# A change to a kernel

A Trainium2 kernel in raw Bass. Each change is traced through the code before it is run; then its result is given, and at the end why.

## The inputs

The reference program's inputs, by name, type and shape:

~~~text
L0_attn_x: float32 [16, 256, 128]
L0_attn_W_in: float32 [128, 512]
L0_attn_conv_w: float32 [4, 1, 256]
L0_attn_conv_b: float32 [256]
L0_attn_W_x: float32 [256, 96]
L0_attn_W_dt: float32 [64, 256]
L0_attn_b_dt: float32 [256]
L0_attn_A_log: float32 [256, 16]
L0_attn_D: float32 [256]
L0_attn_W_out: float32 [256, 128]
L0_ffn_gate_w: float32 [128, 64]
L0_ffn_gate_b: float32 [64]
L0_ffn_w1: float32 [64, 128, 512]
L0_ffn_b1: float32 [64, 512]
L0_ffn_w2: float32 [64, 512, 128]
L0_ffn_b2: float32 [64, 128]
~~~

## The kernel

This version passes the check below. Parts that the changes do not touch are left out, as marked.

~~~python
import concourse.bass as bass
from concourse import mybir
from contextlib import ExitStack
FP = mybir.dt.float32
BF = mybir.dt.bfloat16
I32 = mybir.dt.int32
U32 = mybir.dt.uint32
ALU = mybir.AluOpType
ACT = mybir.ActivationFunctionType
P = 128
T = 4096
D = 128
NI = T // P
E = 64
CAP = 64
H = 512
HC = H // P
K = 3
PAIRS = E // 2
RING = 8
ROUNDS = PAIRS // RING
BS, SEQ = 16, 256
C2 = 2
NS = 16
DTR = 64
KC = 4
CH = 512
NQ = T // CH
EPS = 1e-5
PIECES = [(0, 4), (4, 8), (8, 16), (16, 24), (24, 32)]
OUT_PIECES = [(0, 8), (8, 16), (16, 24), (24, 28), (28, 32)]
PIECE = [next(q for q, (i0, i1) in enumerate(PIECES) if i0 <= 4 * g < i1) for g in range(8)]
class Sems:
    def __init__(self, ctx, nc, prefix):
        self._c, self._nc, self._p, self._d = ctx, nc, prefix, {}
    def again(self, use, totals):
        return Use(self, use, totals)
    def __call__(self, name):
        if name not in self._d:
            self._d[name] = self._c.enter_context(self._nc.semaphore(f"{self._p}_{name}"))
        return self._d[name]
class Use:
    def __init__(self, sems, use, totals):
        self._s, self._u, self._t = sems, use, totals
    def __call__(self, name):
        return self._s(name)
    def at(self, name, value):
        return self._s(name), self._u * self._t[name] + value
LN_TOTALS = dict(stats=NI, meanvar=NI, rstd=13, normed=24, normed_act=8, transposed=8, xT=8)
MOE_TOTALS = dict(logits=4, m8=NI, ix8=NI, ixf=1, mdiff=1, gexp=1, gs=3, V=K, marks=2, mask=2, before=1, offset=1,
                  prefix=1, picked=7, WH=K, WL=1, WL_pool=K - 1, place=K, code=1, code_sb=1, slotcode=1, decode=10, xn_stored=16,
                  zeroed=16 * K, x_psum=PAIRS, xt=PAIRS, h_psum=PAIRS, hs=PAIRS, ht_psum=PAIRS, hb=PAIRS,
                  hT=PAIRS, y_psum=PAIRS, yo=PAIRS, gdiag=K * NI // 4 * 3, sum=8, x=8, x4=K * 8)
def macaron(nc, x_in, W_in, conv_w, conv_b, W_x, W_dt, b_dt, A_log, D_w, W_out,
            gate_w, gate_b, w1, b1, w2, b2, out):
    ctx = ExitStack()
    with ctx:
        def sb(name, shape, dt=FP):
            return ctx.enter_context(nc.sbuf_tensor(name, shape, dt))
        xn_dram = [nc.dram_tensor(f"xn_dram{f}", [T, D], FP).ap() for f in range(2)]
        y_dram = [nc.dram_tensor(f"y_dram{f}", [K * T, D], FP).ap() for f in range(2)]
        X = sb("X", [P, NI, D])
        R1 = sb("R1", [P, 4096])
        R2 = sb("R2", [P, 4096])
        BIG = sb("BIG", [P, 32768])
        ident = sb("ident", [P, P])
        zeros = sb("zeros", [P, 512])
        gw = sb("gw", [P, E])
        gb = sb("gb", [1, E])
        b1T = sb("b1T", [P, PAIRS * HC * 2])
        Win = sb("Win", [P, 2 * C2 * P])
        vrow = sb("vrow", [8, C2 * P])
        vcol = sb("vcol", [P, C2, 8])
        Wx = sb("Wx", [P, C2, DTR + 2 * NS])
        diagD = sb("diagD", [P, C2, P])
        Wdt = sb("Wdt", [DTR, C2 * P])
        Wout = sb("Wout", [P, C2, D])
        An = sb("An", [P, C2, NS])
        sel = sb("sel", [P, 2 * NS], BF)
        state_more = sb("state_more", [P, 2, C2 * CH])
        stack = sb("stack", [P, T], BF)
        st = sb("st", [P, NI, 6])
        mv = sb("mv", [P, NI, 2])
        rstd = sb("rstd", [P, NI])
        rs = sb("rs", [P, 3, NI])
        nmr = sb("nmr", [P, NI])
        gate = sb("gate", [P, NI, K])
        gsum = sb("gsum", [P, NI])
        low = sb("low", [P, K, NI], BF)
        high = sb("high", [P, 1])
        earlier = sb("earlier", [P, P], BF)
        diag_m = sb("diag_m", [P, P], BF)
        ones = sb("ones", [P, E], BF)
        one = sb("one", [1, P])
        ixb = sb("ixb", [P, K, NI], BF)
        ci = sb("ci", [P, PAIRS], I32)
        gtmp = sb("gtmp", [P, 1])
        tok_idx = sb("tok_idx", [P, PAIRS], I32)
        row_idx = sb("row_idx", [P, PAIRS], I32)
        small = stack[:, :].bitcast(FP)
        rows = small[0:E, 0:H]
        m8 = small[:, 640:896].rearrange("p (i k) -> p i k", k=8)
        ix8 = small[:, 896:1152].bitcast(U32).rearrange("p (i k) -> p i k", k=8)
        code_sb = small[:, 1152:1152 + CAP]
        rf = small[:, 1280:1280 + 5 * PAIRS].rearrange("p (m j) -> p m j", m=5)
        XN = R1[:, :].rearrange("p (i d) -> p i d", d=D)
        XT = R2[:, :]
        wbuf = [BIG[:, 2048 * s:2048 * s + 2048] for s in range(RING)]
        wbuf += [R1[:, 2048:4096], state_more[:, :, :].rearrange("p u n -> p (u n)")]
        w1s = [w[:, 0:1024].rearrange("p (a h) -> p a h", a=2) for w in wbuf]
        w2s = [w[:, 1024:2048].rearrange("p (a c d) -> p a c d", a=2, c=HC) for w in wbuf]
        B0 = 2048 * RING
        V = R2[:, 0:3072].bitcast(BF).rearrange("p (k e i) -> p k e i", k=K, i=NI)
        mask = R2[:, 3072:4096].bitcast(BF).rearrange("p (e i) -> p e i", i=NI)
        marks = BIG[:, B0:B0 + 1024].bitcast(BF).rearrange("p (e i) -> p e i", i=NI)
        prefix = BIG[:, B0 + 1024:B0 + 2048].bitcast(BF).rearrange("p (e i) -> p e i", i=NI)
        W = BIG[:, B0 + 2048:B0 + 8192].bitcast(BF)\
            .rearrange("p (k w e i) -> p k w e i", k=K, w=2, i=NI)
        B1 = B0 + 8192
        picked = BIG[:, B1:B1 + 3072].bitcast(BF).rearrange("p (k e i) -> p k e i", k=K, i=NI)
        hs = [BIG[:, B1 + 512 * u:B1 + 512 * u + 512] for u in range(2)]
        hb = [BIG[:, B1 + 1024 + 512 * u:B1 + 1536 + 512 * u] for u in range(2)]
        hT = [BIG[:, B1 + 2048 + 512 * u:B1 + 2560 + 512 * u].rearrange("p (c n) -> p c n", c=HC)
              for u in range(2)]
        xt = [BIG[:, B1 + 3072 + 128 * u:B1 + 3200 + 128 * u] for u in range(2)]
        yo = [BIG[:, B1 + 3328 + 128 * s:B1 + 3456 + 128 * s] for s in range(RING)]
        b2s = [BIG[0:1, B1 + 4352 + 256 * s:B1 + 4608 + 256 * s].rearrange("o (a d) -> o a d", a=2)
               for s in range(RING)]
        B2 = B1 + 4352 + 256 * RING
        iotaE = BIG[:, B2:B2 + 1024].bitcast(BF).rearrange("p (e i) -> p e i", i=NI)
        place = [BIG[:, c:c + 1024].bitcast(BF).rearrange("p (n i) -> p n i", i=NI)
                 for c in (B0, B0 + 1024, B1 + 3072)]
        assert B2 + 1024 <= 32768
        xg = [R1[:, 128 * s:128 * s + 128] for s in range(RING)]
        gdiag = [R2[:, :], BIG[:, B0:B0 + 4096], BIG[:, B0 + 4096:B0 + 8192]]
        YK = BIG[:, 0:K * 4096].rearrange("p (k i d) -> p k i d", k=K, d=D)
        DT, DTU, HH, SG = [BIG[:, 8192 * m:8192 * m + 8192].rearrange("p (h t) -> p h t", h=C2)
                           for m in range(4)]
        cv = BIG[:, 4200:4200 + 2 * C2 * CH].rearrange("p (u h t) -> p u h t", u=2, h=C2)
        ts = R1[0:DTR, 0:2 * CH].rearrange("p (u t) -> p u t", u=2)
        bcr = R1[32:64, 1024:2048].rearrange("p (u t) -> p u t", u=2)
        dA = R1[:, 0:2048].rearrange("p (u h b t) -> p u h b t", u=2, h=C2, b=2)
        prod = R2[:, 0:2048].rearrange("p (u h t) -> p u h t", u=2, h=C2)
        Cs = R2[:, 2048:3072].rearrange("p (u t) -> p u t", u=2)
        AHEAD = 4
        CRED = 2
        ps = ctx.enter_context(nc.psum_tensor("ps", [P, 8, 512], FP))
        L = ps[:, 0:4, :].rearrange("p g (k e) -> p (g k) e", e=E)
        state = [R1[:, 2048:3072], R1[:, 3072:4096], state_more[:, 0, :], state_more[:, 1, :]]
        G = Sems(ctx, nc, "g")
        M = Sems(ctx, nc, "m")
        moe_sems, ln_sems = Sems(ctx, nc, "e"), Sems(ctx, nc, "l")
        F = [moe_sems.again(n, MOE_TOTALS) for n in range(2)]
        LNS = [ln_sems.again(n, LN_TOTALS) for n in range(3)]
        w1v = w1.rearrange("(a j) d h -> j d a h", a=2)
        b2v = b2.rearrange("(a j) d -> j a d", a=2)
        w2v = w2.rearrange("(a j) (p c) d -> j p a (c d)", a=2, c=HC)
        def ln_vector(e, S, before_stats=None):
            for g in range(9):
                for i in range(4 * g, 4 * g + 4) if g < 8 else ():
                    if before_stats:
                        before_stats(i)
                    nc.vector.bn_stats(st[:, i, :], X[:, i, :]).then_inc(S("stats"), 1)
                for i in range(4 * g - 4, 4 * g) if g else ():
                    e.wait_ge(*S.at("stats", i + 1))
                    nc.vector.bn_aggr(mv[:, i, :], st[:, i, :]).then_inc(S("meanvar"), 1)
            n = 0
            def step(instruction):
                nonlocal n
                n += 1
                instruction.then_inc(S("rstd"), 1)
                e.wait_ge(*S.at("rstd", n))
            v, y, z = rs[:, 0, :], rs[:, 1, :], rs[:, 2, :]
            e.wait_ge(*S.at("meanvar", NI))
            step(nc.vector.tensor_scalar(v, mv[:, :, 1], EPS, None, ALU.add))
            step(nc.vector.tensor_single_scalar(z.bitcast(I32), v.bitcast(I32), 1, ALU.arith_shift_right))
            step(nc.vector.tensor_scalar(rstd[:, :].bitcast(I32), z.bitcast(I32), -1.0, float(0x5F3759DF),
                                         ALU.mult, ALU.add))
            for k in range(3):
                step(nc.vector.tensor_tensor(y, rstd[:, :], rstd[:, :], ALU.mult))
                step(nc.vector.scalar_tensor_tensor(out=z, in0=y, scalar=-0.5, in1=v, op0=ALU.mult, op1=ALU.mult))
                step(nc.vector.scalar_tensor_tensor(out=rstd[:, :], in0=z, scalar=1.5, in1=rstd[:, :],
                                                    op0=ALU.add, op1=ALU.mult))
            step(nc.vector.scalar_tensor_tensor(out=nmr[:, :], in0=mv[:, :, 0], scalar=-1.0, in1=rstd[:, :],
                                                op0=ALU.mult, op1=ALU.mult))
            for i in range(NI):
                if i % 4 < 3:
                    nc.vector.tensor_scalar(XN[:, i, :], X[:, i, :], mv[:, i, 0:1], rstd[:, i:i + 1],
                                            ALU.subtract, ALU.mult).then_inc(S("normed"), 1)
        def ln_scalar(e, S):
            e.wait_ge(*S.at("rstd", LN_TOTALS["rstd"]))
            for i in range(3, NI, 4):
                nc.scalar.activation(XN[:, i, :], X[:, i, :], ACT.Identity, bias=nmr[:, i:i + 1],
                                     scale=rstd[:, i:i + 1]).then_inc(S("normed_act"), 1)
        def ln_transpose(e, S, g):
            e.wait_ge(*S.at("normed", 3 * g + 3))
            e.wait_ge(*S.at("normed_act", g + 1))
            if g >= 4:
                e.wait_ge(*S.at("xT", g - 3))
            for k in range(4):
                last = nc.tensor.transpose(ps[:, 4 + g % 4, k * P:(k + 1) * P], XN[:, 4 * g + k, :], ident[:, :])
            last.then_inc(S("transposed"), 1)
        def ln_copy(e, S, g, in_time_order):
            e.wait_ge(*S.at("transposed", g + 1))
            src = ps[:, 4 + g % 4, :].rearrange("d (k p) -> d k p", k=4)
            if in_time_order:
                dst = XT.rearrange("d (p i) -> d i p", i=NI)[:, 4 * g:4 * g + 4, :]
            else:
                dst = XT.rearrange("d (i p) -> d i p", i=NI)[:, 4 * g:4 * g + 4, :]
            nc.scalar.activation(dst, src, ACT.Copy).then_inc(S("xT"), 1)
        EARLY = (2, 3)
        def weights(name, f, r, s):
            if type(r) is int and r == ROUNDS - 1 and s in EARLY:
                b = RING + EARLY.index(s)
                return b, G(f"{name}_{b}"), 16 * (f + 1)
            loads = ROUNDS - (s in EARLY)
            return s, G(f"{name}_{s}"), 16 * (loads * f + r + 1)
        def moe_sync(e, S, f):
            def load_w1(r, s):
                b, loaded, _ = weights("w1", f, r, s)
                e.dma_start(w1s[b], w1v[bass.ds(RING * r + s, 1)].rearrange("o d a h -> (o d) a h"))\
                    .then_inc(loaded, 16)
            def load_w2(r, s):
                b, loaded, _ = weights("w2", f, r, s)
                e.dma_start(wbuf[b][:, 1024:2048].rearrange("p (a h) -> p a h", a=2),
                            w2v[bass.ds(RING * r + s, 1)].rearrange("o p a h -> (o p) a h")).then_inc(loaded, 16)
            def load_b2(r, s):
                e.dma_start(b2s[s], b2v[bass.ds(RING * r + s, 1)]).then_inc(G(f"b2_{s}"), 16)
            def reload_w1(j, s, r):
                if not (type(r) is int and r == ROUNDS - 1 and s in EARLY):
                    e.wait_ge(*S.at("h_psum", j - RING + 1))
                    load_w1(r, s)
            def reload_w2(j, s, r):
                e.wait_ge(*S.at("y_psum", j - RING + 1))
                load_b2(r, s)
                if not (type(r) is int and r == ROUNDS - 1 and s in EARLY):
                    load_w2(r, s)
# ... lines 238 to 243 left out
            load_w2(last, EARLY[1])
            e.wait_ge(*S.at("xn_stored", 16))
            e.wait_ge(*LNS[2 * f].at("transposed", 8))
            load_w1(last, EARLY[0])
# ... lines 248 to 254 left out
            pipeline(e, RING, ROUNDS, [(2, reload_w1), (0, reload_w2)], 1)
            e.wait_ge(*S.at("y_psum", PAIRS))
            for s in range(RING):
                e.wait_ge(G(f"scattered{s}"), 16 * ROUNDS * (f + 1))
# ... lines 259 to 262 left out
        def moe_scalar(e, S, LS, f):
# ... lines 264 to 266 left out
            if f == 0:
                e.wait_ge(G("code"), 5)
            for k in range(K):
                e.wait_ge(*S.at("V", k + 1))
                nc.scalar.activation(W[:, k, 0], V[:, k], ACT.Copy, scale=high[:, 0:1]).then_inc(S("WH"), 1)
            e.wait_ge(*S.at("mdiff", 1))
            nc.scalar.activation(gate[:, :, :], gate[:, :, :], ACT.Exp).then_inc(S("gexp"), 1)
            def xt_copy(j, s, r):
                e.wait_ge(*S.at("x_psum", j + 1))
                if not (type(j) is int and j < 2):
                    e.wait_ge(*S.at("h_psum", j - 1))
                nc.scalar.activation(xt[s % 2], ps[:, 7 * (s % 2), 0:P], ACT.Copy).then_inc(S("xt"), 1)
            def gelu(j, s, r):
                e.wait_ge(*S.at("hb", j + 1))
                if not (type(j) is int and j < 2):
                    e.wait_ge(*S.at("y_psum", j - 1))
                nc.scalar.activation(hT[s % 2].rearrange("p c n -> p (c n)"), hb[s % 2], ACT.Gelu)\
                    .then_inc(S("hT"), 1)
            def gate_diagonals(j, s, r):
                if s % 4 == 3:
                    return
                for k in range(K):
                    nc.scalar.activation(gdiag[k][:, bass.ds(P * j, P)], ident[:, :], ACT.Copy,
                                         scale=gate[:, bass.ds(j, 1), k]).then_inc(S("gdiag"), 1)
# ... lines 291 to 296 left out
        def pipeline(e, ring, rounds, stages, start=0):
            def one(r):
                for s in range(ring):
                    for lead, do in stages:
                        j, slot, rr = ring * r + s + lead, (s + lead) % ring, r + (s + lead) // ring
                        if type(r) is int and not 0 <= j < ring * rounds:
                            continue
                        do(j, slot, rr)
            one(start)
            with e.Fori(start + 1, rounds - 1) as r:
                one(r)
            one(rounds - 1)
        def moe_tensor(e, S, LS, f):
            def logits(g):
                e.wait_ge(*LS.at("xT", 2 * g + 2))
                for k in range(8):
                    i = 8 * g + k
                    last = nc.tensor.matmul(ps[:, g, E * k:E * k + E], XT[:, i * P:i * P + P], gw[:, :],
                                            start=False, stop=(k == 7))
                last.then_inc(S("logits"), 1)
# ... lines 317 to 329 left out
            if f == 0:
                e.wait_ge(G("code"), 5)
            for i in range(NI):
                nc.tensor.matmul(ps[:, 4, 0:E], earlier[:, :], marks[:, :, i], start=(i == 0), stop=False)
            nc.tensor.matmul(ps[:, 4, 0:E], diag_m[:, :], ones[:, :], start=False, stop=True).then_inc(S("before"), 1)
            e.wait_ge(*S.at("WL", 1))
            for k in range(K):
                e.wait_ge(*S.at("WH", k + 1))
                if k:
                    e.wait_ge(*S.at("WL_pool", k))
                e.wait_ge(*S.at("place", k + 1))
                for i in range(NI):
                    last = nc.tensor.matmul(ps[:, 5, 0:CAP], W[:, k].rearrange("p w e i -> p i (w e)")[:, i, :],
                                            place[k][:, :, i], start=(k == 0 and i == 0),
                                            stop=(k == K - 1 and i == NI - 1))
            last.then_inc(S("code"), 1)
            e.wait_ge(*S.at("code_sb", 1))
            for a in range(2):
                last = nc.tensor.matmul(ps[a * CAP:(a + 1) * CAP, 6, 0:2 * PAIRS], code_sb[:, :],
                                        ident[:, :].rearrange("p (w a j) -> p a w j", w=2, a=2)[:, a],
                                        start=True, stop=True)
            last.then_inc(S("slotcode"), 1)
            def later(j):
                return not (type(j) is int and j < 2)
            def t_in(j, s, r):
                e.wait_ge(G(f"gathered{s}"), 16 * (ROUNDS * f + r + 1))
                if later(j):
                    e.wait_ge(*S.at("xt", j - 1))
                nc.tensor.transpose(ps[:, 7 * (s % 2), 0:P], xg[s], ident[:, :]).then_inc(S("x_psum"), 1)
            def mm1(j, s, r):
                e.wait_ge(*S.at("xt", j + 1))
                b, loaded, count = weights("w1", f, r, s)
                e.wait_ge(loaded, count)
                if later(j):
                    e.wait_ge(*S.at("hs", j - 1))
                for a in range(2):
                    last = nc.tensor.matmul(ps[a * CAP:(a + 1) * CAP, 1 + s % 2, :], xt[s % 2][:, a * CAP:(a + 1) * CAP],
                                            w1s[b][:, a, :], start=True, stop=True)
                last.then_inc(S("h_psum"), 1)
            def ht(j, s, r):
                e.wait_ge(*S.at("hs", j + 1))
                if later(j):
                    e.wait_ge(*S.at("hb", j - 1))
                for c in range(HC):
                    last = nc.tensor.transpose(ps[:, 3 + s % 2, c * P:(c + 1) * P],
                                               hs[s % 2].rearrange("n (p c) -> n c p", c=HC)[:, c, :], ident[:, :])
                last.then_inc(S("ht_psum"), 1)
# ... lines 377 to 381 left out
                    e.wait_ge(*S.at("yo", j - 1))
                e.wait_ge(G(f"b2_{s}"), 16 * (ROUNDS * f + r + 1))
                for a in range(2):
                    nc.tensor.matmul(ps[a * CAP:(a + 1) * CAP, 5 + s % 2, 0:D], one[:, 0:CAP], b2s[s][:, a, :],
                                     start=True, stop=False)
                for c in range(HC):
                    for a in range(2):
                        last = nc.tensor.matmul(ps[a * CAP:(a + 1) * CAP, 5 + s % 2, 0:D],
                                                hT[s % 2][:, c, a * CAP:(a + 1) * CAP], w2s[b][:, a, c, :],
                                                start=False, stop=(c == HC - 1))
                last.then_inc(S("y_psum"), 1)
            t_in(0, 0, 0)
            t_in(1, 1, 0)
            mm1(0, 0, 0)
            t_in(2, 2, 0)
            mm1(1, 1, 0)
            ht(0, 0, 0)
            pipeline(e, RING, ROUNDS, [(3, t_in), (2, mm1), (1, ht), (0, mm2)])
            e.wait_ge(*S.at("gdiag", MOE_TOTALS["gdiag"]))
            e.wait_ge(*S.at("yo", PAIRS))
            for g in range(8):
                e.wait_ge(G(f"yk{PIECE[g]}"), 16 * K * (f + 1))
                for i in range(4 * g, 4 * g + 3):
                    for k in range(K):
                        last = nc.tensor.matmul(ps[:, g, (i % 4) * P:(i % 4 + 1) * P],
                                                gdiag[k][:, P * i:P * i + P], YK[:, k, i, :],
                                                start=(k == 0), stop=(k == K - 1))
                last.then_inc(S("sum"), 1)
        def moe_vector(e, S, LS, f, before_stats=None):
            ln_vector(e, LS, before_stats)
            for g in range(5):
                for i in range(8 * g - 8, 8 * g) if g else ():
                    e.wait_ge(*S.at("m8", i + 1))
                    nc.vector.max_index(ix8[:, i, :], m8[:, i, :], L[:, i, :]).then_inc(S("ix8"), 1)
                for i in range(8 * g, 8 * g + 8) if g < 4 else ():
                    e.wait_ge(*S.at("logits", g + 1))
                    nc.vector.max(m8[:, i, :], L[:, i, :]).then_inc(S("m8"), 1)
            e.wait_ge(*S.at("ix8", NI))
            nc.vector.tensor_copy(ixb[:, :, :].rearrange("p k i -> p i k"), ix8[:, :, 0:K]).then_inc(S("ixf"), 1)
            nc.vector.tensor_tensor(gate[:, :, :], m8[:, :, 0:K], m8[:, :, 0:1].broadcast_to([P, NI, K]),
                                    ALU.subtract).then_inc(S("mdiff"), 1)
            e.wait_ge(*S.at("ixf", 1))
            e.wait_ge(G("code"), 5 + f)
            for k in range(K):
                nc.vector.tensor_tensor(V[:, k], iotaE, ixb[:, k, :].unsqueeze(1).broadcast_to([P, E, NI]),
                                        ALU.is_equal).then_inc(S("V"), 1)
            for k in range(1, K):
                e.wait_ge(*S.at("V", k + 1))
                if k > 1:
                    e.wait_ge(*S.at("marks", k - 1))
                nc.vector.tensor_tensor(marks, V[:, 0] if k == 1 else marks, V[:, k], ALU.add)\
                    .then_inc(S("marks"), 1)
            nc.vector.tensor_tensor(W[:, 0, 1], V[:, 0], low[:, 0, :].unsqueeze(1).broadcast_to([P, E, NI]),
                                    ALU.mult).then_inc(S("WL"), 1)
            e.wait_ge(*S.at("before", 1))
            nc.vector.scalar_tensor_tensor(out=marks[:, :, 0], in0=ps[:, 4, 0:E], scalar=float(2 * CAP),
                                           in1=marks[:, :, 0], op0=ALU.min, op1=ALU.add).then_inc(S("offset"), 1)
            e.wait_ge(*S.at("offset", 1))
            e.wait_ge(*S.at("mask", 2))
            nc.vector.tensor_tensor_scan(prefix.rearrange("p e i -> p (e i)"), mask.rearrange("p e i -> p (e i)"),
                                         marks.rearrange("p e i -> p (e i)"), 0.0, ALU.mult, ALU.add)\
                .then_inc(S("prefix"), 1)
            e.wait_ge(*S.at("prefix", 1))
            nc.vector.tensor_tensor(picked, V, prefix.unsqueeze(1).broadcast_to([P, K, E, NI]), ALU.mult)\
                .then_inc(S("picked"), 1)
            half = E // 2
            for n in range(6):
                e.wait_ge(*S.at("picked", n + 1))
                nc.vector.tensor_tensor(picked[:, :, 0:half], picked[:, :, 0:half], picked[:, :, half:2 * half],
                                        ALU.add).then_inc(S("picked"), 1)
                half //= 2
            e.wait_ge(*S.at("picked", 7))
            for k in range(K):
                nc.vector.tensor_tensor(place[k], iotaE, picked[:, k, 0:1, :].broadcast_to([P, CAP, NI]),
                                        ALU.is_equal).then_inc(S("place"), 1)
            e.wait_ge(*S.at("gexp", 1))
            nc.vector.reduce_sum(gsum[:, :], gate[:, :, :], axis=mybir.AxisListType.X).then_inc(S("gs"), 1)
            e.wait_ge(*S.at("gs", 1))
            nc.vector.reciprocal(gsum[:, :], gsum[:, :]).then_inc(S("gs"), 1)
            e.wait_ge(*S.at("gs", 2))
            nc.vector.scalar_tensor_tensor(out=gate[:, :, :], in0=gate[:, :, :], scalar=0.5,
                                           in1=gsum[:, :].unsqueeze(2).broadcast_to([P, NI, K]),
                                           op0=ALU.mult, op1=ALU.mult).then_inc(S("gs"), 1)
            n = 0
            def dec(instruction):
                nonlocal n
                n += 1
                instruction.then_inc(S("decode"), 1)
                e.wait_ge(*S.at("decode", n))
            high_part, low_part = ps[:, 6, 0:PAIRS], ps[:, 6, PAIRS:2 * PAIRS]
            k32, base, tok, row, empty = [rf[:, m, :] for m in range(5)]
            e.wait_ge(*S.at("code", 1))
            nc.vector.tensor_copy(code_sb[:, :], ps[:, 5, 0:CAP]).then_inc(S("code_sb"), 1)
            e.wait_ge(*S.at("slotcode", 1))
            dec(nc.vector.tensor_copy(ci[:, :], low_part))
            dec(nc.vector.tensor_single_scalar(ci[:, :], ci[:, :], 32 * K, ALU.bitwise_and))
            dec(nc.vector.tensor_copy(k32, ci[:, :]))
            dec(nc.vector.tensor_scalar(base, high_part, float(NI), float(-NI), ALU.mult, ALU.add))
            dec(nc.vector.tensor_tensor(base, base, low_part, ALU.add))
            dec(nc.vector.tensor_tensor(tok, base, k32, ALU.subtract))
            dec(nc.vector.tensor_scalar(tok_idx[:, :], tok, 0.0, None, ALU.max))
            nc.vector.tensor_scalar(empty, high_part, 0.0, float(2 * K * T), ALU.is_equal, ALU.mult)\
                .then_inc(S("decode"), 1)
            nc.vector.scalar_tensor_tensor(out=row, in0=k32, scalar=float(T // 32), in1=tok,
                                           op0=ALU.mult, op1=ALU.add).then_inc(S("decode"), 1)
            e.wait_ge(*S.at("decode", 9))
            nc.vector.tensor_tensor(row_idx[:, :], row, empty, ALU.add).then_inc(S("decode"), 1)
            def later(j):
                return not (type(j) is int and j < 2)
            def h_copy(j, s, r):
                e.wait_ge(*S.at("h_psum", j + 1))
                if later(j):
                    e.wait_ge(*S.at("ht_psum", j - 1))
                nc.vector.tensor_copy(hs[s % 2], ps[:, 1 + s % 2, :]).then_inc(S("hs"), 1)
            def bias1(j, s, r):
                e.wait_ge(*S.at("ht_psum", j + 1))
                if later(j):
                    e.wait_ge(*S.at("hT", j - 1))
                bias = b1T[:, bass.ds(2 * HC * j, 2 * HC)].unsqueeze(2).broadcast_to([P, 2 * HC, CAP])
                nc.vector.tensor_tensor(hb[s % 2].rearrange("p (c n) -> p c n", n=CAP),
                                        ps[:, 3 + s % 2, :].rearrange("p (c n) -> p c n", n=CAP), bias,
                                        ALU.add).then_inc(S("hb"), 1)
            def y_copy(j, s, r):
                e.wait_ge(*S.at("y_psum", j + 1))
                if f or not (type(r) is int and r == 0):
                    e.wait_ge(G(f"scattered{s}"), 16 * (ROUNDS * f + r))
                nc.vector.tensor_copy(yo[s], ps[:, 5 + s % 2, 0:D]).then_inc(S("yo"), 1)
            h_copy(0, 0, 0)
            h_copy(1, 1, 0)
            bias1(0, 0, 0)
            pipeline(e, RING, ROUNDS, [(2, h_copy), (1, bias1), (0, y_copy)])
        def moe_residual(e, S, f, g):
            i = 4 * g + 3
            e.wait_ge(G(f"yk{PIECE[g]}"), 16 * K * (f + 1))
            for k in range(K):
                if k:
                    e.wait_ge(*S.at("x4", K * g + k))
                nc.vector.scalar_tensor_tensor(out=X[:, i, :], in0=YK[:, k, i, :], scalar=gate[:, i, k:k + 1],
                                               in1=X[:, i, :], op0=ALU.mult, op1=ALU.add).then_inc(S("x4"), 1)
                if k == 0:
                    e.wait_ge(*S.at("sum", g + 1))
                    t = X[:, 4 * g:4 * g + 3, :].rearrange("p i d -> p (i d)")
                    nc.vector.tensor_tensor(t, t, ps[:, g, 0:3 * D], ALU.add).then_inc(S("x"), 1)
        def moe_residual_ahead(e, S, i):
            if i % 4 == 0:
                if i == 0:
                    moe_residual(e, S, 0, 0)
                if i + 4 < NI:
                    moe_residual(e, S, 0, i // 4 + 1)
                e.wait_ge(*S.at("x", i // 4 + 1))
                e.wait_ge(*S.at("x4", K * (i // 4 + 1)))
        def moe_pool(e, S, LS, f):
            e.wait_ge(*LS.at("normed", 24))
            e.wait_ge(*LS.at("normed_act", 8))
            e.dma_start(xn_dram[f].rearrange("(p i) d -> p (i d)", p=P), R1[:, :]).then_inc(S("xn_stored"), 16)
            e.wait_ge(*S.at("logits", 4))
            nc.gpsimd.memset(mask, 1.0).then_inc(S("mask"), 1)
            e.wait_ge(*S.at("mask", 1))
            nc.gpsimd.memset(mask[:, :, 0:1], 0.0).then_inc(S("mask"), 1)
            for k in range(1, K):
                e.wait_ge(*S.at("V", k + 1))
                nc.gpsimd.tensor_tensor(W[:, k, 1], V[:, k], low[:, k, :].unsqueeze(1).broadcast_to([P, E, NI]),
                                        ALU.mult).then_inc(S("WL_pool"), 1)
            e.wait_ge(*S.at("xn_stored", 16))
            e.wait_ge(*S.at("decode", 7))
            def gather(j):
                s = j % RING
                if j >= RING:
                    e.wait_ge(*S.at("x_psum", j - RING + 1))
                nc.gpsimd.indirect_dma_start(
                    xg[s], None, xn_dram[f], bass.IndirectOffsetOnAxis(tok_idx[:, j:j + 1].bitcast(U32), 0),
                    bounds_check=T - 1, oob_is_err=False).then_inc(G(f"gathered{s}"), 16)
            for j in range(RING):
                gather(j)
            e.wait_ge(*S.at("decode", 10))
            if f == 0:
                e.wait_ge(*S.at("zeroed", 16 * K))
            else:
                e.wait_ge(M("zeroed"), 16 * K)
            for j in range(PAIRS):
                s = j % RING
                e.wait_ge(*S.at("yo", j + 1))
                nc.gpsimd.indirect_dma_start(
                    y_dram[f], bass.IndirectOffsetOnAxis(row_idx[:, j:j + 1].bitcast(U32), 0), yo[s], None,
                    bounds_check=K * T - 1, oob_is_err=False).then_inc(G(f"scattered{s}"), 16)
                if j + RING < PAIRS:
                    gather(j + RING)
        def mamba_tensor(e):
            LS = LNS[1]
            e.wait_ge(*F[0].at("x", 8))
            for g in range(8):
                ln_transpose(e, LS, g)
            e.wait_ge(*LS.at("xT", 8))
            def raw(q, u, r):
                e.wait_ge(M("conv"), 2 * (q - 2 + CRED) + 2)
                for m in range(2):
                    last = nc.tensor.matmul(ps[:, 2 * u + m, :], Win[:, m * P:(m + 1) * P],
                                            XT[:, bass.ds(CH * q, CH)], start=True, stop=True)
                last.then_inc(M("raw_psum"), 1)
            def gates(q, u, r):
                e.wait_ge(M("sg"), q - 2 + CRED + 1)
                for m in range(2):
                    last = nc.tensor.matmul(ps[:, 4 + 2 * u + m, :], Win[:, (2 + m) * P:(3 + m) * P],
                                            XT[:, bass.ds(CH * q, CH)], start=True, stop=True)
                last.then_inc(M("gate_psum"), 1)
            pipeline(e, 2, NQ // 2, [(0, raw), (0, gates)])
            def x_proj(q, u, r):
                e.wait_ge(M("h"), q + 1 + CRED)
                e.wait_ge(M("ts"), q - 2 + CRED + 1)
                e.wait_ge(M("rest"), q - 2 + CRED + 1)
                for h in range(C2):
                    last = nc.tensor.matmul(ps[0:DTR + 2 * NS, u, :], Wx[:, h, :], HH[:, h, bass.ds(CH * q, CH)],
                                            start=(h == 0), stop=(h == C2 - 1))
                last.then_inc(M("x_psum"), 1)
            def dt_proj(q, u, r):
                e.wait_ge(M("ts"), q + 1 + CRED)
                e.wait_ge(M("z"), q - 2 + CRED + 1)
                for h in range(C2):
                    last = nc.tensor.matmul(ps[:, 2 + 2 * u + h, :], Wdt[:, h * P:(h + 1) * P], ts[:, u, :],
                                            start=True, stop=True)
                last.then_inc(M("dt_psum"), 1)
            e.wait_ge(M("conv"), 2 * (NQ - 1 + CRED))
            x_proj(0, 0, 0)
            x_proj(1, 1, 0)
            e.wait_ge(M("conv"), 2 * (NQ + CRED))
            e.wait_ge(M("sg"), NQ + CRED)
            pipeline(e, 2, NQ // 2, [(0, dt_proj), (2, x_proj)])
            e.wait_ge(M("z"), NQ + CRED)
            e.wait_ge(M("stack"), NQ + CRED)
            e.wait_ge(M("diagD"), C2)
            def spread_b(q, n):
                step = NS * q + n
                e.wait_ge(M("dbu"), step - 2 + CRED + 1)
                nc.tensor.matmul(ps[:, 2 * (n % 2), :], sel[0:96, n:n + 1].broadcast_to([96, P]), stack[0:96, bass.ds(CH * q, CH)],
                                 start=True, stop=True).then_inc(M("b_psum"), 1)
            def spread_c(q, n):
                step = NS * q + n
                e.wait_ge(M("cs"), step - 2 + CRED + 1)
                nc.tensor.matmul(ps[:, 1 + 2 * (n % 2), :], sel[0:96, NS + n:NS + n + 1].broadcast_to([96, P]), stack[0:96, bass.ds(CH * q, CH)],
                                 start=True, stop=True).then_inc(M("c_psum"), 1)
            def chunk(q, u, last_chunk):
                for n in range(NS):
                    for ahead, spread in ((3, spread_c), (4, spread_b)):
                        if n + ahead < NS:
                            spread(q, n + ahead)
                        elif not last_chunk:
                            spread(q + 1, n + ahead - NS)
                    if n == 0:
                        e.wait_ge(M("y"), q - 2 + CRED + 1)
                        for h in range(C2):
                            nc.tensor.matmul(ps[:, 4 + 2 * u + h, :], diagD[:, h, :], HH[:, h, bass.ds(CH * q, CH)],
                                             start=True, stop=False)
                    e.wait_ge(M("prod"), NS * q + n + 1 + AHEAD)
                    for h in range(C2):
                        last = nc.tensor.matmul(ps[:, 4 + 2 * u + h, :], ident[:, :], prod[:, n % 2, h, :],
                                                start=False, stop=(n == NS - 1))
                    last.then_inc(M("summed"), 1)
            for n in range(4):
                spread_b(0, n)
                if n < 3:
                    spread_c(0, n)
            with e.Fori(0, NQ // 2 - 1) as r:
                for u in range(2):
                    chunk(2 * r + u, u, False)
            for u in range(2):
# ... lines 647 to 657 left out
        def mamba_scalar(e):
            LS = LNS[1]
            def own_wait():
                e.sem_inc(M("held"), 1)
# ... lines 662 to 664 left out
            def last_tap(q, u, r):
                e.wait_ge(M("raw_psum"), q + 1)
                e.wait_ge(M("h"), q - 2 + CRED + 1)
                for h in range(C2):
                    last = nc.scalar.activation(cv[:, u, h, :], ps[:, 2 * u + h, :], ACT.Identity,
                                                bias=vcol[:, h, 4:5], scale=vcol[:, h, 3:4])
                last.then_inc(M("last_tap"), 1)
            def gate_silu(q, u, r):
                e.wait_ge(M("gate_psum"), q + 1)
                own_wait()
                nc.scalar.activation(SG[:, :, bass.ds(CH * q, CH)], ps[:, 4 + 2 * u:6 + 2 * u, :], ACT.Silu)\
                    .then_inc(M("sg"), 1)
            def h_silu(q, u, r):
                e.wait_ge(M("conv"), 2 * (q + 1 + CRED))
                own_wait()
                nc.scalar.activation(HH[:, :, bass.ds(CH * q, CH)], cv[:, u, :, :], ACT.Silu).then_inc(M("h"), 1)
# ... lines 681 to 683 left out
            def x_parts(q, u, r):
                e.wait_ge(M("x_psum"), q + 1)
                e.wait_ge(M("dt_psum"), q - 2 + CRED + 1)
                nc.scalar.activation(ts[:, u, :], ps[0:DTR, u, :], ACT.Copy).then_inc(M("ts"), 1)
                nc.scalar.activation(stack[0:32, bass.ds(CH * q, CH)], ps[DTR:DTR + 2 * NS, u, :], ACT.Copy)\
                    .then_inc(M("hi"), 1)
            def mid(q, u, r):
                e.wait_ge(M("rest"), q + 1 + CRED)
                own_wait()
                nc.scalar.activation(stack[32:64, bass.ds(CH * q, CH)], bcr[:, u, :], ACT.Copy).then_inc(M("mid"), 1)
            def exponential(q, u, r):
                e.wait_ge(M("minus_abs"), q + 1)
                own_wait()
                t = DTU[:, :, bass.ds(CH * q, CH)]
                nc.scalar.activation(t, t, ACT.Exp).then_inc(M("exp"), 1)
# ... lines 699 to 723 left out
        def mamba_vector(e):
            ln_vector(e, LNS[1], lambda i: moe_residual_ahead(e, F[0], i))
            def conv(q, u, r):
                e.wait_ge(M("last_tap"), q + 1)
                for k in range(KC - 1):
                    back = KC - 1 - k
                    for h in range(C2):
                        o = cv[:, u, h, :].rearrange("p (b t) -> p b t", b=2)[:, :, back:]
                        row = ps[:, 2 * u + h, :].rearrange("p (b t) -> p b t", b=2)[:, :, 0:SEQ - back]
                        if k:
                            e.wait_ge(M("tap"), 2 * C2 * q + C2 * (k - 1) + h + 1)
                        nc.vector.scalar_tensor_tensor(out=o, in0=row, scalar=vcol[:, h, k:k + 1], in1=o,
                                                       op0=ALU.mult, op1=ALU.add)\
                            .then_inc(M("tap" if k < KC - 2 else "conv"), 1)
            pipeline(e, 2, NQ // 2, [(0, conv)])
            def rest(q, u, r):
                e.wait_ge(M("hi"), q + 1)
                e.wait_ge(M("stack"), q - 2 + CRED + 1)
                nc.vector.tensor_tensor(bcr[:, u, :], ps[DTR:DTR + 2 * NS, u, :], stack[0:32, bass.ds(CH * q, CH)],
                                        ALU.subtract).then_inc(M("rest"), 1)
            def z(q, u, r):
                e.wait_ge(M("dt_psum"), q + 1 + CRED)
                for h in range(C2):
                    last = nc.vector.tensor_scalar(DT[:, h, bass.ds(CH * q, CH)], ps[:, 2 + 2 * u + h, :],
                                                   vcol[:, h, 5:6], None, ALU.add)
                last.then_inc(M("z"), 1)
            def minus_abs(q, u, r):
                e.wait_ge(M("z"), q + 1 + CRED)
                t = DT[:, :, bass.ds(CH * q, CH)]
                nc.vector.scalar_tensor_tensor(out=DTU[:, :, bass.ds(CH * q, CH)], in0=t, scalar=-1.0, in1=t,
                                               op0=ALU.mult, op1=ALU.min).then_inc(M("minus_abs"), 1)
            e.wait_ge(M("h"), NQ + CRED)
            rest(0, 0, 0)
# ... lines 757 to 759 left out
            def dt(q):
                e.wait_ge(M("ln"), q + 1)
                t = DT[:, :, bass.ds(CH * q, CH)]
                nc.vector.scalar_tensor_tensor(out=t, in0=t, scalar=0.0, in1=DTU[:, :, bass.ds(CH * q, CH)],
                                               op0=ALU.max, op1=ALU.add).then_inc(M("dt"), 1)
            def dtu(q):
                e.wait_ge(M("dt"), q + 1)
                nc.vector.tensor_tensor(DTU[:, :, bass.ds(CH * q, CH)], DT[:, :, bass.ds(CH * q, CH)],
                                        HH[:, :, bass.ds(CH * q, CH)], ALU.mult).then_inc(M("dtu"), 1)
            def y_out(q, u):
                e.wait_ge(M("summed"), NS * q + NS + CRED)
                t = SG[:, :, bass.ds(CH * q, CH)]
                nc.vector.tensor_tensor(t, ps[:, 4 + 2 * u:6 + 2 * u, :], t, ALU.mult).then_inc(M("y"), 1)
            def times_b(q, n):
                step = NS * q + n
                if n == 0:
                    e.wait_ge(M("dtu"), q + 1)
                e.wait_ge(M("b_psum"), step + 1)
                e.wait_ge(M("prod"), step - AHEAD + AHEAD + 1)
                nc.vector.tensor_tensor(state[n % AHEAD].rearrange("p (h t) -> p h t", h=C2),
                                        DTU[:, :, bass.ds(CH * q, CH)],
                                        ps[:, 2 * (n % 2), :].unsqueeze(1).broadcast_to([P, C2, CH]),
                                        ALU.mult).then_inc(M("dbu"), 1)
            def scan(q, n):
                step = NS * q + n
                e.wait_ge(M("dbu"), step + CRED + 1)
                e.wait_ge(M("dA"), 2 * step + 2)
                nc.vector.tensor_tensor_scan(state[n % AHEAD], dA[:, n % 2].rearrange("p h b t -> p (h b t)"),
                                             state[n % AHEAD], 0.0, ALU.mult, ALU.add).then_inc(M("scanned"), 1)
            def chunk(q, u, first, last, first_two=False):
                for n in range(NS):
                    if n < NS - 1:
                        times_b(q, n + 1)
                    elif not last:
                        times_b(q + 1, 0)
                    scan(q, n)
                    if n == 3 and not first:
                        y_out(q - 1, 1 - u)
                    if n == 9 and not first_two and not last:
                        dtu(q + 1)
# ... lines 800 to 811 left out
        def mamba_residual(e, i):
            def add(g):
                e.wait_ge(M("o_psum"), g + 1)
                t = X[:, 4 * g:4 * g + 4, :].rearrange("p i d -> p (i d)")
                nc.vector.tensor_tensor(t, t, ps[:, g % 2, :], ALU.add).then_inc(M("x"), 1)
            if i % 4 == 0:
                if i == 0:
                    add(0)
                if i + 4 < NI:
                    add(i // 4 + 1)
                e.wait_ge(M("x"), i // 4 + 1)
        def mamba_pool(e):
            def lo(q, u, r):
                e.wait_ge(M("mid"), q + 1)
                nc.gpsimd.tensor_tensor(stack[64:96, bass.ds(CH * q, CH)], bcr[:, u, :],
                                        stack[32:64, bass.ds(CH * q, CH)], ALU.subtract).then_inc(M("stack"), 1)
            lo(0, 0, 0)
            pipeline(e, 2, NQ // 2, [(1, lo)])
# ... lines 830 to 833 left out
            for q in range(3):
                e.wait_ge(M("dt"), q + 1)
                nc.gpsimd.tensor_tensor(DTU[:, :, CH * q:CH * q + CH], DT[:, :, CH * q:CH * q + CH],
                                        HH[:, :, CH * q:CH * q + CH], ALU.mult).then_inc(M("dtu"), 1)
            with e.Fori(0, NQ) as q:
                for n in range(NS):
# ... lines 840 to 843 left out
                    nc.gpsimd.tensor_tensor(prod[:, n % 2], state[n % AHEAD].rearrange("p (h t) -> p h t", h=C2),
                                            Cs[:, n % 2, :].unsqueeze(1).broadcast_to([P, C2, CH]),
                                            ALU.mult).then_inc(M("prod"), 1)
        block = ctx.enter_context(nc.Block())
        @block.sync
# ... lines 849 to 878 left out
        def _(e):
            def expert_numbers():
                nc.gpsimd.iota(iotaE, pattern=[[1, E], [0, NI]], base=0, channel_multiplier=0,
                               allow_small_or_imprecise_dtypes=True).then_inc(G("code"), 1)
            nc.gpsimd.memset(vrow[:, :], 0.0).then_inc(G("vrow0"), 1)
            nc.gpsimd.memset(ident[:, :], 0.0).then_inc(G("id0"), 1)
            nc.gpsimd.memset(zeros[:, :], 0.0).then_inc(G("zeros"), 1)
            e.wait_ge(G("id0"), 1)
            nc.gpsimd.affine_select(out=ident[:, :], in_=ident[:, :], compare_op=ALU.not_equal, fill=1.0, base=0,
                                    pattern=[[-1, P]], channel_multiplier=1).then_inc(G("ident"), 1)
            expert_numbers()
            nc.gpsimd.iota(low[:, :, :], pattern=[[32, K], [1, NI]], base=0, channel_multiplier=0,
                           allow_small_or_imprecise_dtypes=True).then_inc(G("code"), 1)
            nc.gpsimd.iota(high[:, :], pattern=[[0, 1]], base=1, channel_multiplier=1,
                           allow_small_or_imprecise_dtypes=True).then_inc(G("code"), 1)
            nc.gpsimd.memset(earlier[:, :], 1.0).then_inc(G("ones"), 1)
            nc.gpsimd.memset(diag_m[:, :], -1.0).then_inc(G("ones"), 1)
# ... lines 896 to 898 left out
            e.wait_ge(G("one"), 1)
            nc.gpsimd.affine_select(out=earlier[:, :], in_=earlier[:, :], compare_op=ALU.is_gt, fill=0.0, base=0,
                                    pattern=[[1, P]], channel_multiplier=-1).then_inc(G("code"), 1)
            nc.gpsimd.affine_select(out=diag_m[:, :], in_=diag_m[:, :], compare_op=ALU.is_equal, fill=0.0, base=0,
                                    pattern=[[-1, P]], channel_multiplier=1).then_inc(G("code"), 1)
            nc.gpsimd.memset(sel[:, :], 0.0).then_inc(G("sel0"), 1)
            for name in ("sg", "h", "ts", "rest", "z", "dt_psum", "stack", "summed", "dbu",
# ... lines 906 to 911 left out
            for g in range(3):
                e.wait_ge(G("sel"), g)
                part = sel[32 * g:32 * g + 32, :]
                nc.gpsimd.affine_select(out=part, in_=part, compare_op=ALU.not_equal, fill=1.0, base=0,
                                        pattern=[[-1, 2 * NS]], channel_multiplier=1)\
                    .then_inc(G("sel"), 1)
# ... lines 918 to 948 left out
        def _(e):
            moe_vector(e, F[0], LNS[0], 0, lambda i: e.wait_ge(G(f"x{i // 8}"), 16) if i % 8 == 0 else None)
            mamba_vector(e)
            moe_vector(e, F[1], LNS[2], 1, lambda i: mamba_residual(e, i))
            for g in range(8):
                moe_residual(e, F[1], 1, g)
# ... lines 955 to 973 left out
_INS = ['L0_attn_x', 'L0_attn_W_in', 'L0_attn_conv_w', 'L0_attn_conv_b', 'L0_attn_W_x', 'L0_attn_W_dt',
        'L0_attn_b_dt', 'L0_attn_A_log', 'L0_attn_D', 'L0_attn_W_out', 'L0_ffn_gate_w', 'L0_ffn_gate_b',
        'L0_ffn_w1', 'L0_ffn_b1', 'L0_ffn_w2', 'L0_ffn_b2']
_OUTS = [((BS, SEQ, D), 'float32')]
def kernel(**inputs):
# ... lines 979 to 983 left out
    for name in _INS:
        a = _np.ascontiguousarray(inputs[name])
        arrays[f"in_{name}"] = a
        args.append(nc.dram_tensor(f"in_{name}", a.shape, mybir.dt.from_np(a.dtype), kind="ExternalInput").ap())
    for i, (shape, dtype) in enumerate(_OUTS):
        dt = mybir.dt.from_np(_np.dtype(dtype))
        args.append(nc.dram_tensor(f"out_{i}", shape, dt, kind="ExternalOutput").ap())
# ... lines 991 to 994 left out
~~~

## The check

Each version is built for the chip and then run in the instruction-level simulator with its race detector on. The run must end, and the outputs must be finite and agree with the reference within bounds. A version can fail by a data race, a semaphore race, a deadlock, NaN or inf, wrong values, a read of memory that it has not written, or a refusal by the build. The simulator fills memory that was never written with NaN and refuses most reads of bytes that still belong to an earlier tile.

## Change 1, to the kernel above

~~~diff
--- before.py
+++ after.py
@@ -48,7 +48,7 @@
         return self._s(name), self._u * self._t[name] + value
 LN_TOTALS = dict(stats=NI, meanvar=NI, rstd=13, normed=24, normed_act=8, transposed=8, xT=8)
 MOE_TOTALS = dict(logits=4, m8=NI, ix8=NI, ixf=1, mdiff=1, gexp=1, gs=3, V=K, marks=2, mask=2, before=1, offset=1,
-                  prefix=1, picked=7, WH=K, WL=1, WL_pool=K - 1, place=K, code=1, code_sb=1, slotcode=1, decode=10, xn_stored=16,
+                  prefix=1, picked=7, WH=K, WL=1, WL_pool=K - 1, place=K, code=1, code_sb=1, slotcode=1, decode=9, xn_stored=16,
                   zeroed=16 * K, x_psum=PAIRS, xt=PAIRS, h_psum=PAIRS, hs=PAIRS, ht_psum=PAIRS, hb=PAIRS,
                   hT=PAIRS, y_psum=PAIRS, yo=PAIRS, gdiag=K * NI // 4 * 3, sum=8, x=8, x4=K * 8)
 def macaron(nc, x_in, W_in, conv_w, conv_b, W_x, W_dt, b_dt, A_log, D_w, W_out,
@@ -94,6 +94,7 @@
         one = sb("one", [1, P])
         ixb = sb("ixb", [P, K, NI], BF)
         ci = sb("ci", [P, PAIRS], I32)
+        si = sb("si", [P, PAIRS], I32)
         gtmp = sb("gtmp", [P, 1])
         tok_idx = sb("tok_idx", [P, PAIRS], I32)
         row_idx = sb("row_idx", [P, PAIRS], I32)
@@ -469,22 +470,24 @@
                 instruction.then_inc(S("decode"), 1)
                 e.wait_ge(*S.at("decode", n))
             high_part, low_part = ps[:, 6, 0:PAIRS], ps[:, 6, PAIRS:2 * PAIRS]
-            k32, base, tok, row, empty = [rf[:, m, :] for m in range(5)]
+            base, tok, k32, row, empty = [rf[:, m, :] for m in range(5)]
             e.wait_ge(*S.at("code", 1))
             nc.vector.tensor_copy(code_sb[:, :], ps[:, 5, 0:CAP]).then_inc(S("code_sb"), 1)
             e.wait_ge(*S.at("slotcode", 1))
             dec(nc.vector.tensor_copy(ci[:, :], low_part))
-            dec(nc.vector.tensor_single_scalar(ci[:, :], ci[:, :], 32 * K, ALU.bitwise_and))
-            dec(nc.vector.tensor_copy(k32, ci[:, :]))
-            dec(nc.vector.tensor_scalar(base, high_part, float(NI), float(-NI), ALU.mult, ALU.add))
-            dec(nc.vector.tensor_tensor(base, base, low_part, ALU.add))
-            dec(nc.vector.tensor_tensor(tok, base, k32, ALU.subtract))
-            dec(nc.vector.tensor_scalar(tok_idx[:, :], tok, 0.0, None, ALU.max))
+            nc.vector.tensor_single_scalar(si[:, :], ci[:, :], NI - 1, ALU.bitwise_and).then_inc(S("decode"), 1)
+            nc.vector.tensor_scalar(base, high_part, float(NI), float(-NI), ALU.mult, ALU.add).then_inc(S("decode"), 1)
+            e.wait_ge(*S.at("decode", 3))
+            nc.vector.tensor_tensor(tok, base, si[:, :], ALU.add).then_inc(S("decode"), 1)
+            nc.vector.tensor_tensor(k32, low_part, si[:, :], ALU.subtract).then_inc(S("decode"), 1)
+            e.wait_ge(*S.at("decode", 4))
+            nc.vector.tensor_scalar(tok_idx[:, :], tok, 0.0, None, ALU.max).then_inc(S("decode"), 1)
             nc.vector.tensor_scalar(empty, high_part, 0.0, float(2 * K * T), ALU.is_equal, ALU.mult)\
                 .then_inc(S("decode"), 1)
-            nc.vector.scalar_tensor_tensor(out=row, in0=k32, scalar=float(T // 32), in1=tok,
+            e.wait_ge(*S.at("decode", 5))
+            nc.vector.scalar_tensor_tensor(out=row, in0=k32, scalar=float(T // NI), in1=tok,
                                            op0=ALU.mult, op1=ALU.add).then_inc(S("decode"), 1)
-            e.wait_ge(*S.at("decode", 9))
+            e.wait_ge(*S.at("decode", 8))
             nc.vector.tensor_tensor(row_idx[:, :], row, empty, ALU.add).then_inc(S("decode"), 1)
             def later(j):
                 return not (type(j) is int and j < 2)
@@ -543,7 +546,7 @@
                 nc.gpsimd.tensor_tensor(W[:, k, 1], V[:, k], low[:, k, :].unsqueeze(1).broadcast_to([P, E, NI]),
                                         ALU.mult).then_inc(S("WL_pool"), 1)
             e.wait_ge(*S.at("xn_stored", 16))
-            e.wait_ge(*S.at("decode", 7))
+            e.wait_ge(*S.at("decode", 6))
             def gather(j):
                 s = j % RING
                 if j >= RING:
@@ -553,7 +556,7 @@
                     bounds_check=T - 1, oob_is_err=False).then_inc(G(f"gathered{s}"), 16)
             for j in range(RING):
                 gather(j)
-            e.wait_ge(*S.at("decode", 10))
+            e.wait_ge(*S.at("decode", 9))
             if f == 0:
                 e.wait_ge(*S.at("zeroed", 16 * K))
             else:
~~~

### Trace

1. The hunks in order.
 - `MOE_TOTALS`: `decode` goes from 10 to 9. This is the per-use stride of semaphore `decode`.
 - New SBUF tensor `si`, [128, 32] int32, 128 bytes per partition.
 - `moe_vector` decode: the `rf` columns are renamed so that `base`, `tok`, `k32` are m = 0, 1, 2. The mask `32 * K` becomes `NI - 1`, written to `si`. `k32` is now `low_part` minus `si`, several `dec` waits become explicit waits, and `T // 32` becomes `T // NI`. PSUM bank 6 is read.
 - `moe_pool`: the gather wait goes from 7 to 6, and the scatter wait from 10 to 9.

2. Space for `si`. The big tensors are `BIG` 131072 and `X`, `R1`, `R2` 16384 each, 180224 bytes together. The others, in order of declaration:
 - `ident` 512, `zeros` 2048, `gw` 256, `gb` 256, `b1T` 1024, `Win` 2048, `vrow` 1024, `vcol` 64, `Wx` 768, `diagD` 1024, `Wdt` 1024, `Wout` 1024, `An` 128, `sel` 64: 11264.
 - `state_more` 8192 and `stack` 8192: 27648.
 - `st` 768, `mv` 256, `rstd` 128, `rs` 384, `nmr` 128, `gate` 384, `gsum` 128, `low` 192, `high` 4: 30020.
 - `earlier` 256, `diag_m` 256, `ones` 128, `one` 512, `ixb` 192, `ci` 128, `gtmp` 4, `tok_idx` 128, `row_idx` 128: 31752.
 The total is 211976, or 212104 with `si`. The Trainium skill's SBUF page gives 224 KiB minus a 16 KiB descriptor scratch, about 208 KiB, or about 212,800. That leaves about 700 bytes; rounding the two 4-byte tensors up to 32 costs 56. It fits.

3. Arithmetic of a filled slot. `low` comes from pattern `[[32, K], [1, NI]]`, so `low` = 32k + i, and `high` = p + 1. Take p = 5, i = 7, k = 2: `high_part` = 6, `low_part` = 71. `ci` = 71, `si` = 71 & 31 = 7, `base` = 192 - 32 = 160, `tok` = 167, `k32` = 71 - 7 = 64. `row` = 64 * 128 + 167 = 8359 = 2 * 4096 + 167. The former code gave 71 & 96 = 64 and 160 + 71 - 64 = 167. At the extremes, p = 0, i = 0, k = 0 gives `tok` 0 and `row` 0; p = 127, i = 31, k = 2 gives `low_part` 95, `tok` 4095, `row` 12287, which is K * T - 1.

4. Arithmetic of an empty slot. `high_part` = 0 and `low_part` = 0 give `base` -32, `si` 0, `tok` -32, `tok_idx` max(-32, 0) = 0, and `row` -32. `empty` = 2 * 3 * 4096 = 24576, so `row_idx` = 24544, above the bound 12287 and dropped through `oob_is_err=False`. Every value is far below 2^24, the exact range that the Trainium skill's VectorE page gives.

5. Increments of `decode`, counted: 1 `ci`, 2 `si`, 3 `base`, 4 `tok`, 5 `k32`, 6 `tok_idx`, 7 `empty`, 8 `row`, 9 `row_idx`. The total of 9 matches the new constant, so use f = 1 starts at base 9 and its waits are 9 + 1 to 9 + 9. The lone `dec` has n = 1, a wait for 1. A stale helper count is not possible, since `dec` is not called again.

6. Does each reader wait for its writers?
 - `si` reads `ci`: `dec` waits for 1.
 - `tok` reads `base` (3) and `si` (2), after `at("decode", 3)`.
 - `k32` reads `si`, after the same wait.
 - `tok_idx` reads `tok` (4), after wait 4.
 - `row` reads `k32` (5) and `tok` (4), after wait 5.
 - `row_idx` reads `row` (8) and `empty` (7), after wait 8.
 The chain is complete.

7. Can wait 4 be met by the increment of `k32` instead of `tok`, both being in flight? All nine increments come from one engine. The Trainium skill's PSUM page calls the VectorE queue strict FIFO; the fact that a held count covers earlier instructions is also what `ln_vector` rests on, where four `bn_stats` are issued and then `e.wait_ge(*S.at("stats", i + 1))` follows for each. `k32` stands behind `tok` on that queue and has a same-shaped 32-element operand, so the fourth increment is `tok`'s. The same holds for wait 5 with 6 and 7 outstanding. No other engine increments `decode` in the printed lines.

8. Pool waits. `gather` reads `tok_idx`, increment 6, and the wait is `at("decode", 6)`. The scatter reads `row_idx`, increment 9, and the wait is 9. With f = 1 these are 15 and 18, and the final value is 18. Is a wait for the old values left elsewhere? No other printed line names `decode`. Parts of `moe_sync`, `moe_scalar`, `mm2` and others are left out, and nothing is inferred from them.

9. Operand legality. `tensor_tensor(tok, base, si)` mixes fp32 and int32 inputs with an fp32 output. The Trainium skill's VectorE page says that integer operands are converted to FP32. `tensor_tensor(k32, low_part, si)` has one PSUM input and one SBUF input, within the limit of one PSUM tensor. The bitwise instruction has int32 on both sides and an integer immediate, as the replaced one had with `ci` in place. All operands start at partition 0, so the quadrant rule is not touched.

10. Bank 6. `low_part` is now read up to increment 5 and `high_part` up to 7. The next writer of bank 6 is `mm2(1)`, through `5 + s % 2`. The gather may start at count 6, before `empty` has finished, so could `mm2` overtake it? Before `mm2(1)` come `h_copy` and `bias1` for j = 1 on VectorE, both issued after `e.wait_ge(*S.at("decode", 8))`, hence after the reads at 5 and 7. The transposes of `t_in` go to banks 0 and 7 and `mm1` to banks 1 and 2, so bank 6 stays free.

11. Reuse of `ci`, `si` and `rf`. In f = 1 the writes to `si` come after `tok` and `k32` of f = 0, which wait 8 covers. The `rf` columns are permuted within the same 160 floats at `small[:, 1280:1440]`, beyond `code_sb` at 1152 to 1216 and `ix8` up to 1152. `row_idx`'s read of `row` and `empty` is covered by the Pool wait for 9 ahead of every scatter, and the mamba phase's writes of `stack` come after those scatters' results. `si` is written whole before its first read.

12. Weighing. The riskiest new accesses are the reads of `si` and `base` by `tok`, which `e.wait_ge(*S.at("decode", 3))` closes, and the later PSUM read of `low_part`, which wait 8 closes ahead of `h_copy`. The counts 9, 6 and 9 agree with the totals, and the arithmetic matches in full and empty slots. The remaining doubt is the mixed-dtype operand at the build and lines left out. The forecast is a pass.

Verdict before the run: it passes the check (chance of passing: 88 in 100).

### Result

The version passed the check.

## Why change 1 passed

A near version failed with a data race:

~~~text
RaceCondition: Single-core race (core 0)
READ(stack) without proper synchronization with prior op WRITE(stack) which is DVE instruction #194, but this READ is only synchronized with DVE instructions through #193.
Prior Instruction I-2967 : DVE TensorTensor out=[dt.float32@stack_set+1344:[[2048, 128], [1, 32]]] in=[dt.float32@ps_set+3104:[[4096, 128], [1, 32]], dt.int32@si_set:[[32, 128], [1, 32]]] op=AluOpType.subtract  update:S[e_decode]++1
[cut]
~~~

From that version to this one:

~~~diff
--- before.py
+++ after.py
@@ -485,4 +485,5 @@
             nc.vector.tensor_scalar(empty, high_part, 0.0, float(2 * K * T), ALU.is_equal, ALU.mult)\
                 .then_inc(S("decode"), 1)
+            e.wait_ge(*S.at("decode", 5))
             nc.vector.scalar_tensor_tensor(out=row, in0=k32, scalar=float(T // NI), in1=tok,
                                            op0=ALU.mult, op1=ALU.add).then_inc(S("decode"), 1)
~~~

The likeliest place to break was `row`, which reads both `tok` (increment 4) and `k32` (increment 5) after the explicit waits replaced `dec`. `e.wait_ge(*S.at("decode", 5))` keeps it right. The nine increments run `ci`, `si`, `base`, `tok`, `k32`, `tok_idx`, `empty`, `row`, `row_idx`. They match `decode=9` and the Pool waits of 6 and 9.

The near version lacks only that line, so its last wait before `row` is for 4. The message names DVE instruction #194, a subtract of `si` from `ps` written at `stack_set+1344`. That is `k32`: 1280 + 2 * 32 = 1344. Synchronization reached only #193, which is `tok`. The message cuts off the reader; it is likely `row`, the next reader of `k32`.

The deciding rule comes from the message: a read must be synchronized with its same-engine writer, and queue order is not enough. The Trainium skill's VectorE page likewise says that the DRAIN does not make a same-engine read-after-write safe. It also measured that one intervening DVE op removes the stale read. Two (`tok_idx`, `empty`) stand between `k32` and `row`, so harm from the near version on a chip is not run and unclear. In the kernel before the change, `dec` waited after each write that `row` reads.

The trace in hindsight. Step 6 decided it: "`row` reads `k32` (5) and `tok` (4), after wait 5", the line the near version lacks. Step 12 did not rank that read as the riskiest.

Step 7 is false in "four `bn_stats` are issued and then" the waits follow: the loop issues groups 0 and 1, eight `bn_stats`, before the first `stats` wait.

Step 11 rests on a guess where it says that the writes of `stack` "come after those scatters' results"; no line is quoted. Step 10 uses `mm2`, which is partly left out, though its bank expression `5 + s % 2` is printed.

The pass settles step 12's doubt about the mixed-dtype operands, and the space for `si`, as far as the build and the simulator go.

To carry over. When a wait after every VectorE instruction is thinned to waits at chosen counts, number the increments and check for each reader that the last wait before it reaches its latest writer, even on the same engine.
